# A change to a kernel

A Trainium2 kernel in raw Bass. Each change is traced through the code before it is run; then its result is given, and at the end why.

## The inputs

From the reference program:

~~~python
kernel_name = 'mk_adaln_d1_jaxref_r4_b06c38'
~~~

The reference program's inputs, by name, type and shape:

~~~text
L0_attn_x: float32 [1, 2048, 512]
L0_attn_w_qkv: float32 [512, 1536]
L0_attn_b_qkv: float32 [1536]
L0_attn_w_out: float32 [512, 512]
L0_attn_b_out: float32 [512]
L0_ffn_gate_up_packed: int32 [2816, 64]
L0_ffn_gate_up_scales: float16 [4, 2816]
L0_ffn_down_packed: int32 [512, 176]
L0_ffn_down_scales: float16 [11, 512]
L0_c: float32 [1, 512]
L0_wmod: float32 [512, 3072]
~~~

## The kernel

This version passes the check below. Parts that the changes do not touch are left out, as marked.

~~~python
from contextlib import ExitStack
import concourse.bass as bass
from concourse import mybir
P = 128
S, D, H = 2048, 512, 16
HD = D // H
KT = D // P
C = 512
TC = C // P
NC = S // C
ST = S // P
HG = P // HD
NG = H // HG
NI = 1408
IT = NI // P
GU = 2 * NI
WG = 16
NIB = 8
DN = IT * D // NG
PC = GU + DN
EPS = 1e-5
RMS_EPS = 1e-6
MASKED = -1e30
M_UNIT = 64.0
DOWN_SCALE = 2.0 ** 14
SA, CA, GA, SB, CB, GB = range(6)
F32, F32R = mybir.dt.float32, mybir.dt.float32r
F16, BF16, I32 = mybir.dt.float16, mybir.dt.bfloat16, mybir.dt.int32
ALU = mybir.AluOpType
ACT = mybir.ActivationFunctionType
X = mybir.AxisListType.X
def attention_and_feed_forward(nc, io, keep):
    BR, XR, PR = 3, 3, 4
    BEHIND = 2
    STRIPS = [slice(n * HD, (n + 1) * HD) for n in range(P // HD)]
    ROWM = 3 * HD
    PIECES = 6
    PW = PC // PIECES
    DOWN_PIECES = DN // PW
    STEPS = [TC * (c + 1) for c in range(NC)]
    NSTEP = sum(STEPS)
    ROUND = [(g, c, k) for g in range(NG) for c in range(NC) for k in range(STEPS[c])]
    START = {(g, c): ROUND.index((g, c, 0)) for g in range(NG) for c in range(NC)}
    LAST = NG - 1
    def units(g, c):
        return [(g, c, t, j, b) for t in range(TC) for j in range(HG) for b in range(c + 1)]
    UNIT = [x for g in range(NG) for c in range(NC) for x in units(g, c)]
    AHEAD = 52
    PLAN = [[] for _ in ROUND]
    ROWS_AT = [[] for _ in ROUND]
    for g in range(NG):
        todo = [x for x in UNIT[AHEAD:] if x[0] == g]
        first, end = (0, START[0, 3] - 3) if g == 0 else (START[g - 1, 3] - 2, START[g, 3] - 2)
        for n, x in enumerate(todo):
            at = first + n * (end - first) // len(todo)
            PLAN[at].append(x)
            if x[2:] == (TC - 1, HG - 1, x[1]):
                ROWS_AT[at + 1].append(x[:2])
                assert at + 1 < START[x[:2]]
    ROWS_AT[0] = [x[:2] for x in UNIT[len(units(0, 0)):AHEAD] if x[2:] == (TC - 1, HG - 1, x[1])] + ROWS_AT[0]
    ROW_ORDER = [(0, 0)] + [x for at in ROWS_AT for x in at]
    assert UNIT[len(units(0, 0)) - 1] == units(0, 0)[-1]
    PIECE_ORDER = [(2 * u + s, p) for u in range(NG // 2)
                   for s, p in sorted(((s, p) for s in range(2) for p in range(PIECES)),
                                      key=lambda x: x[1] < PIECES - DOWN_PIECES)]
    NPIECE = len(PIECE_ORDER)
    PIECES_AT = [[] for _ in ROUND]
    PIECE_STEPS = [START[g, c] + k for g, c, ks in
                   ((0, 3, (0, 3, 6, 9)), (1, 1, (0, 2)), (1, 2, (0, 3, 6)), (1, 3, (0, 3, 6, 9)), (2, 1, (0, 2)),
                    (2, 2, (0, 2, 4, 6)), (2, 3, (0, 2, 4, 6, 8))) for k in ks]
    assert len(PIECE_STEPS) == NPIECE
    for n, at in enumerate(PIECE_STEPS):
        PIECES_AT[at].append(n)
    MOD_AT = {}
    for n, i, at in ((2, 0, 6), (3, 0, 8), (4, 1, 8), (5, 2, 8)):
        for f in range(KT):
            MOD_AT[i, at + f] = (*MOD_AT.get((i, at + f), ()), (n, f))
    GATES_AT = START[1, 0]
    WO_AT = {START[LAST, 1]: 0, START[LAST, 1] + 1: 1, START[LAST, 1] + 2: 2, START[LAST, 2]: 3}
    BIAS_AT = START[LAST, 2] + 2
    Y0_AT = START[LAST, 2] + 4
    SPLIT_AT = {START[LAST, 3] - 1: 0, START[LAST, 3]: 1}
    FRONT_AT = {START[LAST, 3] + 1 + 3 * t: t for t in range(TC)}
    DIAGONAL = [at for at, (g, c, k) in enumerate(ROUND) if k >= TC * c]
    MX0 = 1000
    PACE = 2
    DELAY = 2
    COPIED = BEHIND - 1
    FOLD, TURN, SPREAD, SCALE, SEND = (COPIED + n for n in (1, 3, 3, 6, 6))
    LOAD_AT = 6
    def lo(c, k):
        return max(0, k - TC * c) * P
    def bank_width(c, t, b):
        return (t + 1) * P if b == c else C
    LAG = 2
    HB = LAG + 1
    DB = 2
    TILE = [("gu", 0, 1), ("dn", 0), ("gu", 1, 1), ("slot", 0), ("gu", 0, 2), ("gu", 0, 0), ("dn", 1), ("gu", 1, 2),
            ("slot", 1), ("gu", 0, 3), ("gu", 1, 0), ("dn", 2), ("gu", 1, 3), ("dn", 3)]
    ACC_AT = {(1, 1): 0, (1, 2): 1, (2, 0): 2}
    TAIL_AT = {(2, 1): 0, (2, 2): 1, (3, 1): 2, (3, 2): 3}
    SPLIT_Y_AT = {(2, 1): 0, (2, 2): 1}
    PROD_AT = {(3, 0): 0, (3, 1): 1, (4, 0): 2, (4, 1): 3}
    ROOTS_AT = (5, 1)
    NORM_AT = {(6, 1): (0, 1), (6, 2): (2, 3)}
    TAIL_NORM_AT = {(6, 3): 0, (7, 1): 1, (7, 2): 2, (7, 3): 3}
    TP_AT = {(7, 0): 0, (7, 1): 1, (8, 0): 2, (8, 1): 3}
    SPLIT_H_AT = {(8, 1): 0, (8, 2): 1, (9, 1): 2, (9, 2): 3}
    BIAS_ROWS_AT = {1: (0, 1), 2: (2, 3)}
    FINISH_AT = {8: (0, 1), 9: (2, 3)}
    NT = NC * IT
    def d_place(n, s, k):
        return n * (KT - 1) * 2 + (k - 1) * 2 + s
    LO_PARTS = ((0, 2), (2, 5), (5, IT))
    HOME = 18432
    QK = 2 * KT
    QS = 4
    with ExitStack() as ctx:
        def sb(name, offset, shape, dt=F32):
            return nc.alloc_sbuf_tensor_at(name, shape, dt, offset=HOME + offset)
        def sem(name):
            return ctx.enter_context(nc.semaphore(name))
        q_st = [sb("q_st0", 0, [P, HG, S], F16), sb("q_st1", 69632, [P, HG, S], F16)]
        k_st = [sb("k_st0", 187008, [P, HG, S], F16), sb("k_st1", 86016, [P, HG, S], F16)]
        v_g = [sb("v_g0", 16384, [P, ST, P]), sb("v_g1", 102400, [P, ST, P])]
        w_gu_all = sb("w_gu", 24576, [P, KT * GU], F16)
        w_dn_all = sb("w_dn", 47104, [P, IT * D], F32R)
        prob = sb("prob", 110592, [P, PR, HG, C])
        y = sb("y", 155648, [P, 2, C])
        masked_out = [sb("masked_out0", 159744, [P, C]), sb("masked_out1", 163840, [P, C])]
# ... lines 131 to 134 left out
        down_val = sb("down_val", 177152, [P, PW])
        down_scale = sb("down_scale", 179968, [P, PW], F16)
        down_lo = sb("down_lo", 181376, [P, PW], F32R)
        recip = sb("recip", 184192, [P, C])
        gate_rows = sb("gate_rows", 203392, [P, 2, D])
        gab = sb("gab", 207488, [P, D])
        max_part = sb("max_part", 209536, [P, TC * HG, NC])
        row_max = sb("row_max", 209792, [P, TC * HG])
        max16 = sb("max16", 209856, [P, TC * HG], F16)
        ones = sb("ones", 209888, [P, HD])
        shift = sb("shift", 210016, [P, 1], I32)
        full_scale = sb("full_scale", 210048, [P, 1], F16)
        sc16 = sb("sc16", 210080, [P, GU // P * KT], F16)
        sc = sb("sc", 210272, [P, GU // P * KT])
        eps = sb("eps_c", 210624, [P, 2])
# ... lines 150 to 191 left out
        qf = sb("qf", 155648, [P, 2, C])
        qs = sb("qs", 165888, [P, QS, 2, C], F16)
        vf = sb("vf", 174080, [P, 2, D])
        w_gu = w_gu_all[:, :].rearrange("p (k n) -> p k n", k=KT)
# ... lines 196 to 198 left out
        def banks(*names):
            with ExitStack() as stack:
                return [stack.enter_context(nc.psum_tensor(name, [P, C], F32)) for name in names]
        *tp, qk0, qk1, v0, v1 = banks("tp_a0", "tp_a1", "tp_a2", "tp_a3", "qk_ps0", "qk_ps1", "v_ps0", "v_ps1")
        qk_ps, v_ps = [qk0, qk1], [v0, v1]
        *heads_ps, y_ps, sum_ps = banks("mx_ps0", "mx_ps1", "mx_ps2", "sc_ps0", "sc_ps1", "sc_ps2", "y_ps", "sum_ps")
        mx_ps, sc_ps = heads_ps[:XR], heads_ps[XR:]
        f_ps, acc2, acc3, acc1, acc0, a_ps, *d_ps = banks("f_ps", "acc_ps2", "acc_ps3", "acc_ps1", "acc_ps0", "a_ps",
                                                          "d_ps0", "d_ps1")
        acc_ps = [acc0, acc1, acc2, acc3]
        W_SLICES = [slice(0, P), slice(P, D), slice(D, 2 * D), slice(2 * D, 3 * D)]
# ... lines 210 to 214 left out
        qkv_silu_done = sem("silu_done")
        mod_done = sem("mod_done")
        clamp_step = sem("clamp_step")
        masks_set = sem("masks_set")
# ... lines 219 to 235 left out
        qk_lo_done = sem("qk_lo_done")
# ... lines 237 to 240 left out
        MOD_ORDER = [SA, CA, GA, SB, CB, GB]
        UNITS = [("qk", n) for n in range(QK)] + [("v", n) for n in range(TC)]
        def slices_needed(kind, n):
            return 4 if kind == "v" else 1 if n == 0 else 2 if n < KT else 3
        FIRST_UNITS = {1: 14, 2: 14, 3: 24}
        FIRST_AT = {}
        for i, count in FIRST_UNITS.items():
            slots = QK - 1 if i < NC - 1 else len(UNITS)
            for at in range(slots):
                done = sum(FIRST_UNITS[n] for n in range(1, i))
                FIRST_AT[i, at] = UNIT[done + count * at // slots:done + count * (at + 1) // slots]
        ROW_PLACE = 4
        X_AT = QK - 1
        first_loaded = [sem(f"first_loaded{c}") for c in range(NC)]
        v_first_loaded = [sem(f"v_first_loaded{c}") for c in range(NC)]
        q_loaded = [sem(f"q_loaded{s}") for s in range(2)]
        k_loaded = [sem(f"k_loaded{s}") for s in range(2)]
        v_loaded = [sem(f"v_loaded{s}") for s in range(2)]
        packed_loaded = [sem(f"packed_loaded{n}") for n in range(2)]
        shift_loaded = sem("shift_loaded")
        wo_loaded = sem("wo_loaded")
        wo_split = sem("wo_split")
        scale_loaded = sem("scale_loaded")
        down_scaled = sem("down_scaled")
        down_hi_done = sem("down_hi_done")
        down_lo_done = sem("down_lo_done")
        down_out = sem("down_out")
        consts = sem("consts_b")
        units_loaded = [sem(f"units_loaded{s}") for s in range(2)]
        mx_ready = sem("mx_ready")
        mx_free = sem("mx_free")
        row_max_done = sem("row_max_done")
        max16_done = sem("max16_done")
        sc_ready = sem("sc_ready")
        rows_read = sem("rows_read")
        prob_ready = sem("prob_ready")
        prob_cut = sem("prob_cut")
        step_done = sem("step_done")
        y_copied = sem("y_copied")
        sums_copied = sem("sums_copied")
        sums_out = sem("sums_out")
        folded_loaded = sem("folded_loaded")
        recip_done = sem("recip_done")
        recip_out = sem("recip_out")
        recip_loaded = sem("recip_loaded")
        gates_sent = sem("gates_sent")
        gates_loaded = sem("gates_loaded")
        gate_scaled = sem("gate_scaled")
        y_done = sem("y_done")
        y_out = [sem(f"y_out{n}") for n in range(2)]
        shifted = sem("shifted")
        masked = sem("masked")
        full_scale_set = sem("full_scale_set")
        decoded = sem("decoded")
        scales_loaded = sem("scales_loaded")
        b_loaded = sem("b_loaded")
        lo_loaded = [sem(f"lo_loaded{n}") for n in range(len(LO_PARTS))]
        consts_c = sem("consts_c")
        scaled = sem("scaled")
        gab_done = sem("gab_done")
        y_loaded = sem("y_loaded")
        x_loaded = [sem(f"x_loaded_c{n}") for n in range(3)]
# ... lines 303 to 337 left out
        FIRST_BANKS = (f_ps, acc_ps[2], acc_ps[3], acc_ps[1])
        def is_last_tile(n):
            return n == NT - 1
        def front_bank(i, t):
            return FIRST_BANKS[t % (TC - 1)] if i == 0 else f_ps
        def turn_bank(i, f):
            return FIRST_BANKS[f] if i == 0 else f_ps
        def row_tile(i, t):
            return x1[i % 3][:, t, :]
        @block.sync
        def _(sp):
            sp.dma_start(k_st[0][ROWM:ROWM + 1, :, :], io["minus_unit"]).then_inc(units_loaded[0], 16)
            sp.dma_start(shift[:, :], io["shifts"]).then_inc(shift_loaded, 16)
            def projections():
                for started in (*qk_out, *v_out):
                    sp.sem_inc(started, 1)
                def load_first(i):
                    cols = slice(i * C, (i + 1) * C)
                    if i == 0:
                        sp.wait_ge(w_lo_done, len(W_SLICES))
                    sp.wait_ge(qk_out[0], 32 * i + 33)
                    for stack, tile, parts in ((k_st[0], KT, (0, 1, 0)), (q_st[0], 0, (0, 0, 1))):
                        for n, part in enumerate(parts):
                            sp.dma_start(stack[n * HD:(n + 1) * HD, :, cols],
                                         io["qk_parts"][tile, part].rearrange("(j d) s -> d j s", j=HG)[:, :, cols])\
                              .then_inc(first_loaded[i], 16)
                def load_values(i):
                    for n in range(2):
                        sp.wait_ge(v_out[n], 32 * i + 33)
                    sp.dma_start(v_g[0][:, i * TC:(i + 1) * TC, :],
                                 io["v_rows"][i * C:(i + 1) * C, 0:P].rearrange("(t p) d -> p t d", p=P))\
                      .then_inc(v_first_loaded[i], 16)
                def load_x(i):
                    sp.dma_start(qkv_xs[:, :, :], io["x"][bass.ds(i * C, C), :]
                                 .rearrange("(t p) d -> p t d", p=P)).then_inc(qkv_x_loaded, 16)
# ... lines 373 to 399 left out
            projections()
            sp.wait_ge(mod_done, 6)
            sp.dma_start(io["gate_row"].rearrange("g (f p) -> p g f", p=P), keep["gates"][:, :, :],
                         allow_slow_non_contiguous=True).then_inc(gates_sent, 16)
# ... lines 404 to 408 left out
            def fold(n):
                sp.wait_ge(sums_copied, n + 2)
                sp.dma_start(io["sums_row"][:, :], sums_sb[0:P:HD, :]).then_inc(sums_out, 16)
                sp.wait_ge(sums_out, 16 * n + 16)
                sp.dma_start(folded[:, :], io["sums_row"].rearrange("j (i e) -> (j i) e", i=HD)).then_inc(folded_loaded, 16)
            def spread(n):
                sp.wait_ge(recip_done, n + 1)
                sp.dma_start(io["recip_row"].rearrange("j (i e) -> (j i) e", i=HD), folded[:, :]).then_inc(recip_out, 16)
                sp.wait_ge(recip_out, 16 * n + 16)
                sp.wait_ge(y_done, n + 1)
                sp.dma_start(recip[:, :],
                             io["recip_row"].rearrange("j (a e) -> j a e", a=1).to_broadcast([HG, HD, C]))\
                  .then_inc(recip_loaded, 16)
            def load_y(i):
                sp.wait_ge(tp_done, i * KT)
                sp.dma_start(xy[:, :, :], io["y_cols"][:, i * C:(i + 1) * C]
                             .rearrange("(f p) s -> p f s", p=P)).then_inc(y_loaded, 16)
            def load_x(i):
                sp.dma_start(x1[i % 3][:, :, :], io["x"][i * C:(i + 1) * C, :]
                             .rearrange("(t p) d -> p t d", p=P)).then_inc(x_loaded[i % 3], 16)
            def tail(i):
                for t in range(TC):
                    if (i, t) == (NC - 1, TC - 1):
                        sp.wait_ge(last_row_out, 1)
                    else:
                        sp.wait_ge(out_ready, i * TC + t + 1)
                    sp.dma_start(io["out"][i * C + t * P:i * C + (t + 1) * P, :], rows_out[:, t, :]).then_inc(out_sent, 16)
# ... lines 436 to 466 left out
        def _(pool):
# ... lines 468 to 474 left out
            def values(n):
                return code[:, n % 2, :].bitcast(F16).rearrange("p (w h) -> p w h", h=2)[:, :, 1]
            def down_count(n):
                return n // (2 * PIECES) * (2 * DOWN_PIECES) + n % (2 * PIECES)
            def unpack(n):
                g, p = PIECE_ORDER[n]
                pool.wait_ge(masked, n + 1)
                nc.gpsimd.tensor_tensor(w_gu_all[:, g * GU + p * PW:g * GU + (p + 1) * PW], values(n),
                                        full_scale[:, :].to_broadcast([P, PW]), ALU.mult).then_inc(decoded, 1)
# ... lines 484 to 502 left out
            def load_scale(d):
                pool.dma_start(down_scale[:, :], io["down_scales"][d * PW:(d + 1) * PW].partition_broadcast(P))\
                    .then_inc(scale_loaded, 16)
            def load_piece(n):
                if n >= 2:
                    pool.wait_ge(masked, n - 1)
                g, p = PIECE_ORDER[n]
                pool.dma_start(packed[:, n % 2, :], io["packed"][g, :, p * PW:(p + 1) * PW])\
                    .then_inc(packed_loaded[n % 2], 16)
            def send(n):
                pool.wait_ge(y_done, n + 2)
                g, c = divmod(n, NC)
                pool.dma_start(io["y_cols"][g * P:(g + 1) * P, c * C:(c + 1) * C], y[:, c % 2, :])\
                    .then_inc(y_out[n % 2], 16)
            def gate_out_weights(k):
                if k == 0:
                    pool.wait_ge(wo_loaded, 16)
                    pool.wait_ge(gates_loaded, 16)
                nc.gpsimd.tensor_tensor(wo_stage[:, k, :], wo_stage[:, k, :], gate_rows[:, 0, :], ALU.mult)\
                  .then_inc(wo_split, 1)
                pool.wait_ge(wo_split, 3 * k + 1)
                nc.gpsimd.tensor_copy(wo_hi[:, k, :], wo_stage[:, k, :]).then_inc(wo_split, 1)
                pool.wait_ge(wo_split, 3 * k + 2)
                nc.gpsimd.tensor_tensor(wo_lo[:, k, :], wo_stage[:, k, :], wo_hi[:, k, :].bitcast(F32),
                                        ALU.subtract).then_inc(wo_split, 1)
            def add_bias(i, tiles):
                if 0 in tiles:
                    pool.wait_ge(gab_done, 1)
                    pool.wait_ge(x_loaded[i % 3], i // 3 * 16 + 16)
                for t in tiles:
                    nc.gpsimd.tensor_tensor(row_tile(i, t), row_tile(i, t), gab[:, :], ALU.add)\
                      .then_inc(bias_added, 1)
            def hidden(n):
                pool.wait_ge(silu_done, n + 1)
                pool.wait_ge(d_read, DB + d_place(n, 1, KT - 1) + 1)
                nc.gpsimd.tensor_tensor(h1[:, n % 2, :], h1[:, n % 2, :], gu[:, n % 2, 1, :], ALU.mult)\
                  .then_inc(h1_done, 1)
            def low(n):
                pool.wait_ge(h1_hi_done, n + 1)
                nc.gpsimd.tensor_tensor(h1_lo[:, n % HB, :], h1[:, n % 2, :], h1_hi[:, n % HB, :].bitcast(F32),
                                        ALU.subtract).then_inc(h1_lo_done, 1)
            def finish(i, tiles):
                for t in tiles:
                    pool.wait_ge(normed, i * TC + t + 1)
                    nc.gpsimd.tensor_tensor(rows_out[:, t, :], rows_out[:, t, :], row_tile(i, t), ALU.add)\
                      .then_inc(out_ready, 1)
            OVER = [n for n in range(NG * NC - NC, NG * NC) if START[LAST, n % NC] + STEPS[n % NC] + SEND >= len(ROUND)]
# ... lines 550 to 586 left out
            def cut(at):
                a = lo(*ROUND[at][1:])
                pool.wait_ge(prob_ready, HG * at + HG + 1)
                block = prob[:, at % PR, :, a:a + P]
                nc.gpsimd.affine_select(out=block, in_=block, compare_op=ALU.is_ge, fill=0.0, base=0,
                                        pattern=[[0, HG], [1, P]], channel_multiplier=-1).then_inc(prob_cut, 1)
            load_scale(0)
            load_piece(0)
            load_piece(1)
            for at in range(len(ROUND)):
                if at in DIAGONAL:
                    cut(at)
                for (g, c), start in START.items():
                    if at == start + STEPS[c] + SEND:
                        send(g * NC + c)
                for n in PIECES_AT[at]:
                    if n + 2 < NPIECE:
                        load_piece(n + 2)
                    if n % (2 * PIECES) < 2 * DOWN_PIECES:
                        unpack_down(n)
                    else:
                        unpack(n)
                if at in WO_AT:
                    gate_out_weights(WO_AT[at])
                if at == BIAS_AT:
                    add_bias(0, range(TC))
            pool.wait_ge(step_done, NG * NSTEP + NSTEP + PR)
            pool.wait_ge(down_out, 16 * NG * DOWN_PIECES)
            for (a, b), loaded in zip(LO_PARTS, lo_loaded):
                pool.dma_start(w_dn_lo[:, a:b, :], io["w_dn_lo"].rearrange("p (t o) -> p t o", t=IT)[:, a:b, :])\
                  .then_inc(loaded, 16)
            feed_forward()
        @block.scalar
        def _(act):
            act.sem_inc(prob_ready, 1)
            act.sem_inc(y_copied, 1)
            act.sem_inc(sums_copied, 1)
            act.sem_inc(a_read, 1)
            entry = [0]
            def rows(g, c):
                act.wait_ge(sc_ready, entry[0] + 1)
                for j in range(HG):
                    nc.scalar.copy(q_st[g % 2][ROWM:ROWM + 1, j, c * C:(c + 1) * C],
                                   sc_ps[entry[0] % BR][j * HD:j * HD + 1, :]).then_inc(rows_read, 1)
                entry[0] += 1
            def exponentials(at, g, c, k):
                for j in range(HG):
                    act.wait_ge(sc_ready, entry[0] + 1)
                    if j == 0:
                        act.wait_ge(step_done, at + NSTEP + 1)
                    nc.scalar.activation(prob[:, at % PR, j, lo(c, k):C], sc_ps[entry[0] % BR][:, lo(c, k):C],
                                         ACT.Exp).then_inc(prob_ready, 1)
                    entry[0] += 1
            def copy_out(g, c):
                n = g * NC + c
                act.wait_ge(step_done, START[g, c] + STEPS[c] + NSTEP + PR)
                if n >= 2:
                    act.wait_ge(y_out[n % 2], 16 * (n // 2))
                nc.scalar.copy(y[:, c % 2, :], y_ps[:, :]).then_inc(y_copied, 1)
                if n:
                    act.wait_ge(sums_out, 16 * n)
                nc.scalar.copy(sums_sb[:, :], sum_ps[:, :]).then_inc(sums_copied, 1)
            def deviation(i):
                act.wait_ge(mv_done, i * TC + TC)
                nc.scalar.activation(rstd[:, 0, :], mv[:, :, 1], ACT.Sqrt, bias=eps[:, 0:1]).then_inc(sd_done, 1)
            def modulate(i, f):
                act.wait_ge(tp_done, i * KT + f + 1)
                nc.scalar.activation(ht[:, f, :], turn_bank(i, f)[:, :], ACT.Identity,
                                     bias=keep["ffn_mod"][:, 0, f:f + 1],
                                     scale=keep["ffn_mod"][:, 1, f:f + 1]).then_inc(ht_done, 1)
            def first_sum(n, s):
                act.wait_ge(h1_done, max(n, 1))
                act.wait_ge(a_ready, 2 * n + s + 1)
                nc.scalar.activation(gu[:, n % 2, s, :], a_ps[:, :], ACT.Copy,
                                     scale=sc_gu[:, s * IT + n % IT, 0:1]).then_inc(a_read, 1)
            def silu(n):
                act.wait_ge(d_read, DB + d_place(n, 0, KT - 1) + 1)
                act.wait_ge(h1_lo_done, max(n, 1))
                nc.scalar.activation(h1[:, n % 2, :], gu[:, n % 2, 0, :], ACT.Silu).then_inc(silu_done, 1)
            def high(n):
                if is_last_tile(n):
                    act.wait_ge(last_h1_done, 1)
                else:
                    act.wait_ge(h1_done, n + 2)
                nc.scalar.activation(h1_hi[:, n % HB, :], h1[:, n % 2, :], ACT.Copy).then_inc(h1_hi_done, 1)
            def acc_out(i, t):
                if i and t == 0:
                    act.wait_ge(out_sent, i * (16 * TC))
                act.wait_ge(acc_ready, i * TC + t + 1)
                nc.scalar.copy(rows_out[:, t, :], acc_ps[t][:, :]).then_inc(acc_copied, 1)
            def square_rows(i, t):
                act.wait_ge(acc_copied, i * TC + t + 1)
                if t:
                    act.wait_ge(rows_squared, i * TC + t)
                nc.scalar.activation(squares[:, :], rows_out[:, t, :], ACT.Square,
                                     accum_out=sq[:, t:t + 1]).then_inc(rows_squared, 1)
            def root(i):
                act.wait_ge(rows_squared, i * TC + TC)
                nc.scalar.activation(rms[:, 0, :], sq[:, :], ACT.Sqrt, bias=eps[:, 1:2], scale=DOWN_SCALE ** 2 / D)\
                  .then_inc(rms_done, 1)
# ... lines 687 to 719 left out
            def load(g, n):
                s = g % 2
                act.wait_ge(step_done, (g - 1) * NSTEP + NSTEP + PR)
                if n == 6:
                    act.dma_start(v_g[s][:, :, :], io["v_rows"][:, g * P:(g + 1) * P].rearrange("(t p) d -> p t d", p=P))\
                      .then_inc(v_loaded[s], 16)
                else:
                    stack, tile, parts, loaded = ((k_st, g + KT, (0, 1, 0), k_loaded),
                                                  (q_st, g, (0, 0, 1), q_loaded))[n % 2]
                    act.dma_start(stack[s][n // 2 * HD:(n // 2 + 1) * HD, :, :],
                                 io["qk_parts"][tile, parts[n // 2]].rearrange("(j d) s -> d j s", j=HG))\
                      .then_inc(loaded[s], 16)
            def projections():
# ... lines 733 to 737 left out
                def load_mod(n):
                    act.dma_start(mod_w[:, n % 2, :, :], io["wmod"][MOD_ORDER[n]].rearrange("f p k -> p f k"))\
                       .then_inc(mod_loaded[n % 2], 16)
# ... lines 741 to 745 left out
                def deviation(i):
                    act.wait_ge(qkv_mv_done, i * TC + TC)
                    nc.scalar.activation(qkv_rstd[:, 0, :], qkv_mv[:, :, 1], ACT.Sqrt, bias=qkv_eps[:, :]).then_inc(qkv_sd_done, 1)
                def modulate(i, tiles=range(KT)):
                    for f in tiles:
                        act.wait_ge(qkv_tp_done, i * KT + f + 2)
                        act.wait_ge(qkv_h_lo_done, i * KT + 1)
                        nc.scalar.activation(qkv_ht[:, f, :], tp[f][:, :], ACT.Identity, bias=mods[:, SA, f:f + 1],
                                             scale=mods[:, CA, f:f + 1]).then_inc(qkv_ht_done, 1)
                act.wait_ge(const_done, 1)
                deviation(0)
                def high_weights(n):
                    act.wait_ge(w_loaded[n], 16)
                    nc.scalar.activation(w_hi[:, :, W_SLICES[n]], w_stage[:, :, W_SLICES[n]], ACT.Copy).then_inc(w_hi_done, 1)
                high_weights(0)
                high_weights(1)
                act.wait_ge(mod_done, 2)
                modulate(0)
                high_weights(2)
# ... lines 765 to 767 left out
                def chunk(i, more):
                    for n in range(QK):
# ... lines 770 to 776 left out
                        nc.scalar.activation(qf[:, n % 2, :], qk_ps[n % 2][:, :], ACT.Identity,
                                             bias=bias_qk[:, n:n + 1],
                                             scale=HD ** -0.5 if n < KT else 1.0).then_inc(qk_evac, 1)
                        if i in (1, 2) and n == 1:
                            act.wait_ge(mod_done, i + 2)
                            load_mod(i + 3)
                        if not more and n == ROW_PLACE + 1:
# ... lines 784 to 790 left out
            for at, (g, c, k) in enumerate(ROUND):
                if at == 1:
                    act.dma_start(k_st[1][ROWM:ROWM + 1, :, :], io["minus_unit"]).then_inc(units_loaded[1], 16)
                exponentials(at, g, c, k)
                if g + 1 < NG and LOAD_AT <= at - g * NSTEP < LOAD_AT + 7 * PACE and (at - LOAD_AT) % PACE == 0:
# ... lines 796 to 817 left out
        def _(dve):
# ... lines 819 to 824 left out
            def decode(n, half):
                if half == 0:
                    dve.wait_ge(packed_loaded[n % 2], 16 * (n // 2) + 16)
                    nc.vector.tensor_scalar(packed[:, n % 2, :], packed[:, n % 2, :], shift[:, :], 3,
                                            ALU.logical_shift_left, ALU.arith_shift_right).then_inc(shifted, 1)
                else:
                    dve.wait_ge(shifted, n + 1)
                    dve.wait_ge(decoded, n + 1)
                    nc.vector.tensor_scalar(code[:, n % 2, :], packed[:, n % 2, :], 0x8E000000 - 2 ** 32, None,
                                            ALU.bitwise_and).then_inc(masked, 1)
            unit, chunks = [0], [0]
            def maxima(todo):
                for g, c, t, j, b in todo:
# ... lines 838 to 842 left out
                    if b == c:
                        if n >= 2:
                            dve.wait_ge(mx_free, n - 1 + MX0 + XR)
                        nc.vector.tensor_tensor_reduce(masked_out[n % 2][:, 0:w], mx_ps[n % XR][:, 0:w], causal[:, C - w:C],
                                                       1.0, MASKED, ALU.add, ALU.max,
                                                       max_part[:, t * HG + j, b:b + 1]).then_inc(mx_free, 1)
                    else:
                        nc.vector.reduce_max(max_part[:, t * HG + j, b:b + 1], mx_ps[n % XR][:, 0:w], X)\
# ... lines 851 to 859 left out
            def invert_sums(n):
                dve.wait_ge(folded_loaded, 16 * (n + 1))
                nc.vector.reciprocal(folded[:, :], folded[:, :]).then_inc(recip_done, 1)
            def scale_heads(n):
                dve.wait_ge(recip_loaded, 16 * (n + 1))
                dve.wait_ge(y_copied, n + 2)
                nc.vector.tensor_tensor(y[:, n % NC % 2, :], y[:, n % NC % 2, :], recip[:, :], ALU.mult).then_inc(y_done, 1)
            def gates():
                dve.wait_ge(gates_loaded, 16)
                dve.wait_ge(b_loaded, 16)
                dve.wait_ge(scales_loaded, 16)
                nc.vector.tensor_tensor(gab[:, :], gab[:, :], gate_rows[:, 0, :], ALU.mult).then_inc(gab_done, 1)
                nc.vector.tensor_scalar(gate_rows[:, 1, :], gate_rows[:, 1, :], DOWN_SCALE, None, ALU.mult)\
                  .then_inc(gate_scaled, 1)
                nc.vector.tensor_copy(sc[:, :], sc16[:, :]).then_inc(scaled, 1)
            def split_y(i, t):
                if t == 0:
                    dve.wait_ge(y_loaded, i * 16 + 16)
                dve.wait_ge(prod_ready, i * TC + max(0, t - 1) + 1)
                cols = slice(t * P, (t + 1) * P)
                nc.vector.tensor_copy(y_hi[:, t % 2, :, :], xy[:, :, cols]).then_inc(y_hi_done, 1)
                dve.wait_ge(y_hi_done, i * TC + t + 1)
                nc.vector.tensor_tensor(y_lo[:, t % 2, :, :], xy[:, :, cols], y_hi[:, t % 2, :, :].bitcast(F32),
                                        ALU.subtract).then_inc(y_lo_done, 1)
            def residual(i, t):
                dve.wait_ge(prod_ready, i * TC + t + 2)
                dve.wait_ge(bias_added, i * TC + t + 1)
                nc.vector.tensor_tensor(row_tile(i, t), row_tile(i, t), front_bank(i, t)[:, :], ALU.add)\
                  .then_inc(x1_done, 1)
            def statistics(i, t):
                dve.wait_ge(x1_done, i * TC + t + 2)
                dve.sem_inc(rows_seen, 1)
                nc.vector.bn_stats(stats[:, t, :], row_tile(i, t)).then_inc(stats_done, 1)
                dve.wait_ge(stats_done, i * TC + t + 1)
                dve.sem_inc(rows_seen, 1)
                nc.vector.bn_aggr(mv[:, t, :], stats[:, t, :]).then_inc(mv_done, 1)
            def normalize(i, tiles):
                if 0 in tiles:
                    dve.wait_ge(sd_done, i + 1)
                    nc.vector.reciprocal(rstd[:, 1, :], rstd[:, 0, :]).then_inc(rstd_done, 1)
                    dve.wait_ge(rstd_done, i + 1)
                    dve.wait_ge(y_lo_done, i * TC + TC)
                for t in tiles:
                    nc.vector.tensor_scalar(xy[:, t, :], row_tile(i, t), mv[:, t, 0:1], rstd[:, 1, t:t + 1],
                                            ALU.subtract, ALU.mult).then_inc(xn_done, 1)
            def split_h(i, f):
                dve.wait_ge(ht_done, i * KT + f + 1)
                nc.vector.tensor_copy(h_hi[i % 2][:, f, :], ht[:, f, :]).then_inc(h_hi_done, 1)
                dve.wait_ge(h_hi_done, i * KT + f + 1)
                nc.vector.tensor_tensor(h_lo[i % 2][:, f, :], ht[:, f, :], h_hi[i % 2][:, f, :],
                                        ALU.subtract).then_inc(h_lo_done, 1)
            def add_group(n, s, k):
                m = d_place(n, s, k)
                dve.wait_ge(d_ready, m + 1)
                if k == 1:
                    dve.wait_ge(a_read, 2 * n + s + 2)
                else:
                    dve.wait_ge(d_read, DB + d_place(n, s, k - 1) + 1)
                nc.vector.scalar_tensor_tensor(out=gu[:, n % 2, s, :], in0=d_ps[m % DB][:, :],
                                               scalar=sc_gu[:, s * IT + n % IT, k:k + 1], in1=gu[:, n % 2, s, :],
                                               op0=ALU.mult, op1=ALU.add).then_inc(d_read, 1)
            def tail_norm(i, t):
                if t == 0:
                    dve.wait_ge(rms_done, i + 1)
                    nc.vector.reciprocal(rms[:, 1, :], rms[:, 0, :]).then_inc(rms_inv, 1)
                    dve.wait_ge(rms_inv, i + 1)
                nc.vector.scalar_tensor_tensor(out=rows_out[:, t, :], in0=rows_out[:, t, :], scalar=rms[:, 1, t:t + 1],
                                               in1=gate_rows[:, 1, :], op0=ALU.mult, op1=ALU.mult).then_inc(normed, 1)
            def hidden_last(n):
                dve.wait_ge(silu_done, n + 1)
                dve.wait_ge(d_read, DB + d_place(n, 1, KT - 1) + 1)
                nc.vector.tensor_tensor(h1[:, n % 2, :], h1[:, n % 2, :], gu[:, n % 2, 1, :], ALU.mult)\
                  .then_inc(last_h1_done, 1)
                dve.wait_ge(h1_hi_done, n + 1)
                nc.vector.tensor_tensor(h1_lo[:, n % HB, :], h1[:, n % 2, :], h1_hi[:, n % HB, :].bitcast(F32),
                                        ALU.subtract).then_inc(last_h1_lo_done, 1)
            def rows_last(i):
                dve.wait_ge(out_sent, i * (16 * TC))
                for t in range(TC):
                    dve.wait_ge(rms_done, i + t + 1)
                    nc.vector.reciprocal(rms[:, 1, t:t + 1], rms[:, 0, t:t + 1]).then_inc(rms_inv, 1)
                    dve.wait_ge(rms_inv, i + t + 1)
                    nc.vector.scalar_tensor_tensor(out=rows_out[:, t, :], in0=acc_ps[t][:, :], scalar=rms[:, 1, t:t + 1],
                                                   in1=gate_rows[:, 1, :], op0=ALU.mult, op1=ALU.mult)\
                      .then_inc(normed, 1)
                dve.wait_ge(normed, i * TC + TC)
                nc.vector.tensor_tensor(rows_out[:, TC - 1, :], rows_out[:, TC - 1, :], row_tile(i, TC - 1), ALU.add)\
                  .then_inc(last_row_out, 1)
# ... lines 948 to 976 left out
            def projections():
# ... lines 978 to 980 left out
                def statistics(i, t):
                    if i == 0:
                        dve.wait_ge(x0_loaded[t], 16)
                    elif t == 0:
                        dve.wait_ge(qkv_x_loaded, i * 16)
                    nc.vector.bn_stats(qkv_stats[:, t, :], qkv_xs[:, t, :]).then_inc(qkv_stats_done, 1)
                    dve.wait_ge(qkv_stats_done, i * TC + t + 1)
                    dve.sem_inc(stats_seen, 1)
                    nc.vector.bn_aggr(qkv_mv[:, t, :], qkv_stats[:, t, :]).then_inc(qkv_mv_done, 1)
                def normalize(i):
                    dve.wait_ge(qkv_sd_done, i + 1)
                    nc.vector.reciprocal(qkv_rstd[:, 1, :], qkv_rstd[:, 0, :]).then_inc(qkv_rstd_done, 1)
                    dve.wait_ge(qkv_rstd_done, i + 1)
                    dve.wait_ge(qkv_tp_done, i * KT + 1)
                    for t in range(TC):
                        nc.vector.tensor_scalar(qkv_xn[:, t, :], qkv_xs[:, t, :], qkv_mv[:, t, 0:1], qkv_rstd[:, 1, t:t + 1],
                                                ALU.subtract, ALU.mult).then_inc(qkv_xn_done, 1)
                def split_h(i, tiles=range(KT)):
                    if i > 1:
                        dve.wait_ge(qk_ready, (i - 1) * QK + 1)
                        dve.wait_ge(v_ready, (i - 1) * TC + 1)
                    for f in tiles:
                        dve.wait_ge(qkv_ht_done, i * KT + f + 2)
                        nc.vector.tensor_copy(qkv_h_hi[:, i % 2, f, :], qkv_ht[:, f, :]).then_inc(qkv_h_hi_done, 1)
                        dve.wait_ge(qkv_h_hi_done, i * KT + f + 1)
                        nc.vector.tensor_tensor(qkv_h_lo[:, i % 2, f, :], qkv_ht[:, f, :], qkv_h_hi[:, i % 2, f, :].bitcast(F32),
                                                ALU.subtract).then_inc(qkv_h_lo_done, 1)
                def low_weights(n):
                    dve.wait_ge(w_hi_done, n + 1)
                    nc.vector.tensor_tensor(w_lo[:, :, W_SLICES[n]], w_stage[:, :, W_SLICES[n]],
                                            w_hi[:, :, W_SLICES[n]].bitcast(F32), ALU.subtract).then_inc(w_lo_done, 1)
                products = [0]
                def modulation(n, f):
# ... lines 1014 to 1025 left out
                    if m in (CA, CB):
                        nc.vector.tensor_scalar(mods[:, m, :], mods[:, m, :], 1.0, None, ALU.add).then_inc(mod_done, 1)
                    elif m in (GA, GB):
                        g = 0 if m == GA else 1
# ... lines 1030 to 1039 left out
                        nc.vector.scalar_tensor_tensor(out=keep["gates"][:, g, :], in0=mods[:, m, :], scalar=-1.0,
                                                       in1=absg[:, g, :], op0=ALU.add, op1=ALU.mult)\
                          .then_inc(mod_done, 1)
                    else:
                        nc.vector.tensor_scalar(mods[:, m, :], mods[:, m, :], 1.0, None, ALU.mult).then_inc(mod_done, 1)
                    if m in (SB, CB):
                        dve.wait_ge(mod_done, n + 1)
                        nc.vector.tensor_copy(keep["ffn_mod"][:, m - SB, :], mods[:, m, :]).then_inc(clamp_step, 1)
                        products[0] += 1
# ... lines 1049 to 1063 left out
                def chunk(i, more):
                    for at, (kind, n) in enumerate(UNITS):
                        if kind == "qk":
# ... lines 1067 to 1070 left out
                            nc.vector.tensor_tensor(qs[:, n % QS, 1, :], qf[:, n % 2, :], qs[:, n % QS, 0, :],
                                                    ALU.subtract).then_inc(qk_lo_done, 1)
                        else:
                            dve.wait_ge(v_ready, i * TC + n + 2)
                            dve.wait_ge(v_out[n % 2], i * (16 * TC // 2) + 16 * (n // 2) + 1)
# ... lines 1076 to 1082 left out
                        if more and at in (QK, QK + 1):
                            split_h(i + 1, (0, 1) if at == QK else (2, 3))
                        for n_mod, f in MOD_AT.get((i, at), ()):
                            modulation(n_mod, f)
# ... lines 1087 to 1090 left out
            for at in range(len(ROUND)):
# ... lines 1092 to 1096 left out
                for part in range(KT):
                    a, b = len(todo) * part // KT, len(todo) * (part + 1) // KT
                    maxima(todo[a:b])
                    for (g, c), start in START.items():
                        if at == start + STEPS[c] + TURN and part == 0:
                            invert_sums(g * NC + c)
                        if at == start + STEPS[c] + SCALE and part == 0:
                            scale_heads(g * NC + c)
                    for n in PIECES_AT[at] if part % 2 == 0 else []:
                        decode(n, part // 2)
                if at in FRONT_AT:
# ... lines 1108 to 1120 left out
        def _(pe):
            pe.sem_inc(step_done, NSTEP + PR)
            pe.sem_inc(prod_ready, 1)
            unit, exps, copies = [0], [0], [0]
            readers = []
            def unit_scores(x):
                g, c, t, j, b = x
# ... lines 1128 to 1130 left out
                q0 = c * C + t * P
                pe.wait_ge(mx_free, MX0 + n + 1)
                for m, strip in enumerate(STRIPS):
                    last = nc.tensor.matmul(mx_ps[bank][strip, 0:w], q_st[s][0:ROWM, j, q0 + m * HD:q0 + (m + 1) * HD],
                                            k_st[s][0:ROWM, j, b * C:b * C + w], start=True, stop=True,
                                            tile_position=(0, m * HD))
                last.then_inc(mx_ready, 1)
                unit[0] += 1
            def wait_free():
                if len(readers) >= BR:
                    pe.wait_ge(*readers[-BR])
            def maxima(todo):
                for x in todo:
                    g = x[0]
                    if g == 0 and (unit[0] == AHEAD or x[2:] == (0, 0, 0)):
                        pe.wait_ge(first_loaded[x[1]], 96)
                    if g == 1 and x[1:] == (0, 0, 0, 0):
                        pe.wait_ge(units_loaded[1], 16)
                    if g and x[1:] == (0, 0, 0, 0):
                        pe.wait_ge(q_loaded[g % 2], 48 * ((g - 1) // 2 + 1))
                        pe.wait_ge(k_loaded[g % 2], 48 * ((g - 1) // 2 + 1))
                    unit_scores(x)
            def rows(g, c):
                pe.wait_ge(max16_done, ROW_ORDER.index((g, c)) + 1)
                bank = sc_ps[len(readers) % BR]
                wait_free()
                copies[0] += 1
                readers.append((rows_read, HG * copies[0]))
                for j in range(HG):
                    for t in range(TC):
                        last = nc.tensor.matmul(bank[j * HD:j * HD + 1, t * P:(t + 1) * P],
                                                max16[:, t * HG + j:t * HG + j + 1], keep["ident16"][:, :],
                                                start=True, stop=True, tile_position=(0, j * HD))
                last.then_inc(sc_ready, 1)
            def scores(g, c, k, heads):
                a, s = lo(c, k), g % 2
                for j in heads:
                    bank = sc_ps[len(readers) % BR]
                    wait_free()
                    if k == 0 and j == 0:
                        pe.wait_ge(rows_read, HG * (ROW_ORDER.index((g, c)) + 1))
                    exps[0] += 1
                    readers.append((prob_ready, exps[0] + 1))
                    for m, strip in enumerate(STRIPS):
                        last = nc.tensor.matmul(bank[strip, a:C],
                                                k_st[s][0:ROWM + 1, j, k * P + m * HD:k * P + (m + 1) * HD],
                                                q_st[s][0:ROWM + 1, j, c * C + a:(c + 1) * C],
                                                start=True, stop=True, tile_position=(0, m * HD))
                    last.then_inc(sc_ready, 1)
            def values_product(at):
                g, c, k = ROUND[at]
                a = lo(c, k)
                pe.wait_ge(prob_ready, HG * at + HG + 1)
                if at in DIAGONAL:
                    pe.wait_ge(prob_cut, DIAGONAL.index(at) + 1)
                if g == 0 and k == 0:
                    pe.wait_ge(v_first_loaded[c], 16)
                elif k == c == 0:
                    pe.wait_ge(v_loaded[g % 2], (g - 1) // 2 * 16 + 16)
                if at == 0:
                    pe.wait_ge(v_evac, NC * TC + 2)
                if k == 0:
                    pe.wait_ge(y_copied, g * NC + c + 1)
                for j in range(HG):
                    nc.tensor.matmul(y_ps[j * HD:(j + 1) * HD, a:C], v_g[g % 2][:, k, j * HD:(j + 1) * HD],
                                     prob[:, at % PR, j, a:C], start=(k == 0), stop=(k == STEPS[c] - 1),
                                     tile_position=(0, j * HD))
            def sums(at):
                g, c, k = ROUND[at]
                a = lo(c, k)
                if k == 0:
                    pe.wait_ge(sums_copied, g * NC + c + 1)
                for j in range(HG):
                    last = nc.tensor.matmul(sum_ps[j * HD:(j + 1) * HD, a:C], ones[:, :],
                                            prob[:, at % PR, j, a:C], start=(k == 0), stop=(k == STEPS[c] - 1),
                                            tile_position=(0, j * HD))
                last.then_inc(step_done, 1)
            def out_product(i, t):
# ... lines 1209 to 1222 left out
            def transposes(i, f):
                if f == 0:
                    pe.wait_ge(x1_done, i * TC + TC + 1)
                    pe.wait_ge(xn_done, i * TC + TC)
                elif turn_bank(i, f) is f_ps:
                    pe.wait_ge(ht_done, i * KT + f)
                for t in range(TC):
                    last = nc.tensor.transpose(turn_bank(i, f)[:, t * P:(t + 1) * P], xy[:, t, f * P:(f + 1) * P], ident[:, :])
                last.then_inc(tp_done, 1)
            def group_sum(n, s, k):
                i, o = divmod(n, IT)
                cols = slice((s * IT + o) * P, (s * IT + o + 1) * P)
                if o == s == 0:
                    pe.wait_ge(h_lo_done, i * KT + k + 1)
                if k:
# ... lines 1238 to 1242 left out
                    out, ready = d_ps[m % DB], d_ready
                else:
                    pe.wait_ge(a_read, 2 * n + s + 1)
                    out, ready = a_ps, a_ready
# ... lines 1247 to 1249 left out
            def down(n, r):
                i, t = divmod(n, IT)
                if r == 0:
                    if is_last_tile(n):
                        pe.wait_ge(last_h1_lo_done, 1)
                    else:
                        pe.wait_ge(h1_lo_done, n + 2)
                if t == 0 and i:
                    pe.wait_ge(acc_copied, (i - 1) * TC + r + 1)
                for (a, _), loaded in zip(LO_PARTS, lo_loaded):
                    if (n, r) == (a, 0):
                        pe.wait_ge(loaded, 16)
                toks = slice(r * P, (r + 1) * P)
                nc.tensor.matmul(acc_ps[r][:, :], h1_hi[:, n % HB, toks], w_dn[:, t, :], start=(t == 0), stop=False)
                nc.tensor.matmul(acc_ps[r][:, :], h1_hi[:, n % HB, toks], w_dn_lo[:, t, :], start=False, stop=False)
# ... lines 1265 to 1286 left out
            def projections():
# ... lines 1288 to 1290 left out
                def transposes(i):
                    pe.wait_ge(qkv_xn_done, i * TC + TC)
                    for f in range(KT):
                        pe.wait_ge(qkv_ht_done, i * KT + 1)
                        for t in range(TC):
                            last = nc.tensor.transpose(tp[f][:, t * P:(t + 1) * P], qkv_xn[:, t, f * P:(f + 1) * P],
                                                       keep["ident"][:, :])
                        last.then_inc(qkv_tp_done, 1)
                def project(i, kind, n):
# ... lines 1300 to 1305 left out
                    for f in range(KT):
# ... lines 1307 to 1319 left out
                        for m, (stat, mov) in enumerate(parts):
                            last = nc.tensor.matmul(out[:, :], stat, mov, start=(f == 0 and m == 0),
                                                    stop=(f == KT - 1 and m == 2))
                    last.then_inc(qk_ready if kind == "qk" else v_ready, 1)
                def chunk(i, more):
                    for u, (kind, n) in enumerate(UNITS):
# ... lines 1326 to 1369 left out
def adaln_layer(nc, io):
    with ExitStack() as ctx:
        def sb(name, shape, dt=F32):
            return ctx.enter_context(nc.sbuf_tensor(name, shape, dt))
# ... lines 1374 to 1378 left out
        io["w_dn_lo"] = nc.dram_tensor("w_dn_lo", [P, IT * D], F32R, kind="Internal").ap()
        for name, shape, dt in (("qk_parts", [2 * KT, 2, P, S], F16), ("v_rows", [S, D], F32), ("y_cols", [D, S], F32),
                                ("gate_row", [2, D], F32),
                                ("sums_row", [HG, C], F32), ("recip_row", [HG, C], F32)):
            io[name] = nc.dram_tensor(name, shape, dt, kind="Internal").ap()
        attention_and_feed_forward(nc, io, keep)
def kernel(L0_attn_x, L0_attn_w_qkv, L0_attn_b_qkv, L0_attn_w_out, L0_attn_b_out, L0_ffn_gate_up_packed,
# ... lines 1386 to 1389 left out
    def nibble_order(n):
        return np.arange(n).reshape(n // P, WG, NIB).transpose(0, 2, 1).reshape(n)
# ... lines 1392 to 1397 left out
    arrays = {
# ... lines 1399 to 1407 left out
        "packed": np.tile(np.concatenate([gu, dn], axis=2), (1, NIB, 1)),
# ... lines 1409 to 1414 left out
    io = {k: nc.dram_tensor(f"in_{k}", v.shape, mybir.dt.from_np(v.dtype), kind="ExternalInput").ap()
          for k, v in arrays.items()}
    io["out"] = nc.dram_tensor("out_0", (S, D), F32, kind="ExternalOutput").ap()
# ... lines 1418 to 1423 left out
~~~

## The check

Each version is built for the chip and then run in the instruction-level simulator with its race detector on. The run must end, and the outputs must be finite and agree with the reference within bounds. A version can fail by a data race, a semaphore race, a deadlock, NaN or inf, wrong values, a read of memory that it has not written, or a refusal by the build. The simulator fills memory that was never written with NaN and refuses most reads of bytes that still belong to an earlier tile.

## Change 1, to the kernel above

~~~diff
--- before.py
+++ after.py
@@ -50,7 +50,7 @@
     ROWS_AT = [[] for _ in ROUND]
     for g in range(NG):
         todo = [x for x in UNIT[AHEAD:] if x[0] == g]
-        first, end = (0, START[0, 3] - 3) if g == 0 else (START[g - 1, 3] - 2, START[g, 3] - 2)
+        first, end = (0, START[0, 3] - 4) if g == 0 else (START[g - 1, 3] - 4, START[g, 3] - 4)
         for n, x in enumerate(todo):
             at = first + n * (end - first) // len(todo)
             PLAN[at].append(x)
@@ -272,7 +272,9 @@
         row_max_done = sem("row_max_done")
         max16_done = sem("max16_done")
         sc_ready = sem("sc_ready")
-        rows_read = sem("rows_read")
+        rows_copied = sem("rows_copied")
+        rows_landed = sem("rows_landed")
+        row_stage = sb("row_stage", 169984, [P, C], F16)
         prob_ready = sem("prob_ready")
         prob_cut = sem("prob_cut")
         step_done = sem("step_done")
@@ -624,10 +626,16 @@
             act.sem_inc(a_read, 1)
             entry = [0]
             def rows(g, c):
+                n = ROW_ORDER.index((g, c))
+                if n == 0:
+                    act.wait_ge(mod_done, 6)
+                else:
+                    act.wait_ge(rows_landed, 16 * n)
                 act.wait_ge(sc_ready, entry[0] + 1)
-                for j in range(HG):
-                    nc.scalar.copy(q_st[g % 2][ROWM:ROWM + 1, j, c * C:(c + 1) * C],
-                                   sc_ps[entry[0] % BR][j * HD:j * HD + 1, :]).then_inc(rows_read, 1)
+                nc.scalar.copy(row_stage[0:P - HD + 1, :], sc_ps[entry[0] % BR][0:P - HD + 1, :]).then_inc(rows_copied, 1)
+                act.wait_ge(rows_copied, n + 1)
+                act.dma_start(q_st[g % 2][ROWM:ROWM + 1, :, c * C:(c + 1) * C],
+                              row_stage[0:P:HD, :]).then_inc(rows_landed, 16)
                 entry[0] += 1
             def exponentials(at, g, c, k):
                 for j in range(HG):
@@ -1155,7 +1163,7 @@
                 bank = sc_ps[len(readers) % BR]
                 wait_free()
                 copies[0] += 1
-                readers.append((rows_read, HG * copies[0]))
+                readers.append((rows_copied, copies[0]))
                 for j in range(HG):
                     for t in range(TC):
                         last = nc.tensor.matmul(bank[j * HD:j * HD + 1, t * P:(t + 1) * P],
@@ -1168,7 +1176,7 @@
                     bank = sc_ps[len(readers) % BR]
                     wait_free()
                     if k == 0 and j == 0:
-                        pe.wait_ge(rows_read, HG * (ROW_ORDER.index((g, c)) + 1))
+                        pe.wait_ge(rows_landed, 16 * (ROW_ORDER.index((g, c)) + 1))
                     exps[0] += 1
                     readers.append((prob_ready, exps[0] + 1))
                     for m, strip in enumerate(STRIPS):
~~~

### Trace

1. The diff by hunk.
 - `first, end`: g=0 now ends at `START[0, 3] - 4`; later groups run from `START[g - 1, 3] - 4` to `START[g, 3] - 4`. This moves `PLAN` and `ROWS_AT`.
 - Semaphores: `rows_read` goes; `rows_copied` and `rows_landed` come, plus `row_stage`, [P, C] F16, offset 169984.
 - ACT `rows`: four one-row copies into `q_st` become one 97-partition copy into `row_stage` and one DMA into row `ROWM` of `q_st`. New waits on `mod_done`, `rows_landed` and `rows_copied`.
 - PE `rows`: the bank reader is `(rows_copied, copies[0])`.
 - PE `scores`: waits `rows_landed` at 16 per entry.

2. Schedule. `STEPS` = 4, 8, 12, 16, `NSTEP` = 40, and the START values of g=0 are 0, 4, 12, 24. Group 0 has 160 units, 108 of them beyond `AHEAD` = 52, spread over 0..20. Unit 95 ends (0,2): n=43 gives at=7 and rows at 8, below START 12. The last, n=107, gives at=19 and rows at 20, below 24. Group 1 has first=20, end=60: (1,0) ends at n=15, at=23, rows 24 < 40; (1,3) has rows 60 < 64. Every printed assert holds.

3. Does g=1 now start too early for its loads? ACT's `load` runs at steps 6, 8, ..., 18 for g+1=1, and PE's first g=1 unit, at 20, waits `q_loaded` and `k_loaded` at 48. For g=2 the loads are at 46..58 and the units start at 60. The waits protect the reads, and the loads have been issued by then.

4. Rows (0,3) and the first g=1 units now share step 20. Before, rows were at 21 and the g=1 units at 22. For later groups the old formula already put both at `START[g, 3] - 2`. The order inside a step lies in left-out lines of the PE loop, so it is not settled here.

5. Semaphore counts. Entry n waits `rows_landed` ≥ 16n, copies, waits `rows_copied` ≥ n+1, then sends the DMA. One row DMA is in flight at a time, so the Trainium skill's warning about two DMAs sharing a semaphore does not apply. `scores` waits 16·(index+1): 16 for (0,0), 32 for the next, 256 for the sixteenth. Reuse of `row_stage` by the next entry is ordered by `rows_landed`. PE frees the bank on `rows_copied`, which counts one per entry as `copies[0]` does.

6. Deadlock? `mod_done` 6 comes from the DVE modulation n=5 at `(2, 8 + f)`, f up to 3, thus within chunk 2. Its weights are loaded by ACT's `load_mod(5)` at i=2, n=1. If rows(0,0) is issued in the last chunk, nothing waits in a circle on printed lines.

7. Operands. The copy starts at partition 0 and reads 97 partitions of PSUM; ACT may read PSUM, and it writes F16 to SBUF. The matmuls write only partitions 0, 32, 64 and 96, so the other rows hold earlier contents. `sc_ps0` stands where `tp_a3` stood in the bank list, and transposes filled that bank; `sc_ps1` and `sc_ps2` stand on the `qk_ps` banks, filled by projections. Those rows are finite and are never sent. The DMA takes `row_stage[0:P:HD, :]`, shape [4, 512], to a [1, 4, 512] destination: 2048 elements each. Whether the builder accepts the unequal rank is not shown; it stays a smaller risk.

8. Who else owns bytes 169984..171007? `qs = sb("qs", 165888, [P, QS, 2, C], F16)` holds 4·2·512·2 = 8192 bytes, to 174080, where `vf` starts. One slot is 2048 bytes and half a slot 1024. 169984 - 165888 = 4096, so `row_stage` is exactly `qs[:, 2, 0, :]`: the high half of tiles n=2 and n=6 in every chunk.

9. When does rows(0,0) run? `ROW_ORDER` sets (0,0) apart, and `ROWS_AT[0]` takes only units from `len(units(0, 0))` = 16 on, so the main loop's plan does not issue it. `ROW_PLACE = 4` and ACT's `if not more and n == ROW_PLACE + 1` point to the last chunk, n=5. The body of that branch is left out, but no other printed place remains for it inside ACT's projections.

10. Is `qs` slot 2 idle at that moment? In chunk 3, tile 2 has been split into it and is being sent to `qk_parts` by DMA; tile 6 will be split into it after n=5. The only new guard is `mod_done` ≥ 6, which chunk 2 already satisfies. It orders ACT after the DVE's modulation of chunk 2, not after chunk 3's splits or sends. The other waits, `sc_ready` and `rows_landed`, do not show that tile 2's send has completed.

11. Can an ACT wait close it by program order? ACT's evacuation for n=5 writes `qf` slot 1, whose reuse concerns the splits of tile 3. That can at most show that tile 2 has been split, not that its DMA has read the slot; for that the DMA page of the Trainium skill gives the completion semaphore. In the other direction, DVE's subtraction for tile 6 reads `qs[:, 2, 0, :]`, and the writer of that half has no printed wait on `rows_copied` or `rows_landed`, both of which are waited on only by ACT and PE.

12. Both sides are therefore unordered: ACT's write against the outgoing DMA of tile 2, and tile 6's high half against the row DMA that reads the staged row. If the bytes were overwritten in fact, the damage would reach `qk_parts` or the max row, but the detector meets the unordered access first.

13. Later phase: `packed`, `code`, `sums_sb` and `folded` are declared in left-out lines, so their overlap with `row_stage` cannot be determined.

14. Weighing: the schedule and counts close. `row_stage` over `qs[:, 2, 0, :]` while the last chunk still uses `qs` stays open and does not depend on luck of timing for a detector. The rank mismatch in the DMA is possible only. The forecast is a data race during the last projection chunk.

Verdict before the run: it fails with a data race (chance of passing: 14 in 100).

### Result

The version failed with a data race.

~~~text
RaceCondition: Single-core race (core 0)
WRITE(row_stage_129) without proper synchronization with prior op READ(qs_127) that updates qk_out2 to 113, but this WRITE only waited on qk_out2 >= 97. The prior op is SDMA packets on HWDGE queue of SP (qSPDynamicHW) engines 0,1,2,3,4,5,6,7,8,9,10,11,12,13,14,15 (#71 on engine 0).
Prior Instruction I-260 :  SP DMACopy wait:S[qk_lo_done]>=28 out=[dt.float16@qk_parts_set+1050112:[[2048, 128], [262144, 2], [1, 512]]] in=[dt.float16@qs_127_set+2048:[[4096, 128], [512, 2], [1, 512]]] queue=qSPDynamicHW mode=Copy oob_is_err=True cce_op=AluOpType.bypass single_packet=False ant_dge_precooked=True  update:S[qk_out2]+=16
Current Instruction I-1334 : ACT TensorCopy wait:S[sc_ready]>=1 out=[dt.float16@row_stage_129_set:[[512, 97], [1, 512]]] in=[dt.float32@sc_ps0_set:[[512, 97], [1, 512]]]  update:S[rows_copied]++1
~~~

## Trying a fix

Steps 8 to 12 found this: `row_stage` lies on `qs[:, 2, 0, :]`. ACT's I-1334 writes it with only `qk_out2` >= 97 behind it, while SP's I-260 reads that slot and raises `qk_out2` to 113. The repair gives `row_stage` the bytes of one write-only `masked_out` buffer.

~~~diff
--- before.py
+++ after.py
@@ -128,5 +128,5 @@
         prob = sb("prob", 110592, [P, PR, HG, C])
         y = sb("y", 155648, [P, 2, C])
-        masked_out = [sb("masked_out0", 159744, [P, C]), sb("masked_out1", 163840, [P, C])]
+        masked_out = [sb("masked_out", 163840, [P, C])] * 2
         causal = sb("causal", 161792, [P, C])
         sums_sb = sb("sums_sb", 153600, [P, C])
@@ -275,5 +275,5 @@
         rows_copied = sem("rows_copied")
         rows_landed = sem("rows_landed")
-        row_stage = sb("row_stage", 169984, [P, C], F16)
+        row_stage = sb("row_stage", 159744, [P, C], F16)
         prob_ready = sem("prob_ready")
         prob_cut = sem("prob_cut")
@@ -850,6 +850,6 @@
                     w = bank_width(c, t, b)
                     if b == c:
-                        if n >= 2:
-                            dve.wait_ge(mx_free, n - 1 + MX0 + XR)
+                        if n:
+                            dve.wait_ge(mx_free, n + MX0 + XR)
                         nc.vector.tensor_tensor_reduce(masked_out[n % 2][:, 0:w], mx_ps[n % XR][:, 0:w], causal[:, C - w:C],
                                                        1.0, MASKED, ALU.add, ALU.max,
~~~

`row_stage` takes 159744 to 160768, past the end of `qf` and before `qs`. `masked_out` keeps one buffer; waiting for `mx_free` at `n + MX0 + XR` completes all n earlier units, so its overwrites are ordered without a circular wait. The remaining risk is a left-out tensor on either range, in the last projection chunk or when feed-forward buffers take over near step 143. The built program already accepted the row DMA, so a pass is likelier than not. Chance of passing: 77 in 100.

The patched version read memory that it had not written, or went out of bounds.

~~~text
RuntimeError: Attempt to read data for psum tensor sc_ps0 (id: 12) accessed memory that's potentially conflicting with
  - tp_a3 (line 201, 
~~~

### A second try, on top of the first

The first fault is gone: `row_stage` raises no race, and one that it hid shows. The message, cut after "line 201", refuses a read through `sc_ps0` of bytes still held by `tp_a3`, the fourth bank. PE's `rows` writes one row per head, partitions 0, 32, 64 and 96, over four column blocks. Change 1 replaced the four one-row copies by a read of `0:P - HD + 1`, 97 partitions; 93 of them were not written as `sc_ps0`. Step 7 expected finite old contents, but the check refuses the read itself. Every row that the copy covers has to be written first. Broadcasting each `max16` column over `HD` stationary columns fills the whole strip `j * HD` to `(j + 1) * HD` and keeps the single copy; four one-row copies would give it up.

~~~diff
--- before.py
+++ after.py
@@ -1167,6 +1167,7 @@
                 for j in range(HG):
                     for t in range(TC):
-                        last = nc.tensor.matmul(bank[j * HD:j * HD + 1, t * P:(t + 1) * P],
-                                                max16[:, t * HG + j:t * HG + j + 1], keep["ident16"][:, :],
+                        last = nc.tensor.matmul(bank[j * HD:(j + 1) * HD, t * P:(t + 1) * P],
+                                                max16[:, t * HG + j:t * HG + j + 1].to_broadcast([P, HD]),
+                                                keep["ident16"][:, :],
                                                 start=True, stop=True, tile_position=(0, j * HD))
                 last.then_inc(sc_ready, 1)
~~~

Four strips of 32 rows and four blocks of 128 columns cover the bank, so each of the 97 copied rows is written, and rows 0, 32, 64 and 96 keep their values. Waits and counts do not change. New is a stationary operand with step 0, which the builder might refuse. A left-out buffer under the new `row_stage` place could still race later in the run. Both seem less likely than a pass. Chance of passing: 73 in 100.

The patched version passed the check.

The pass confirms that the three hunks of the first try and the broadcast work together; none was tested alone, and the patched version was not run on a chip. The overlap with `qs` is cured, and the copy reads written rows. The spare `masked_out` buffer is given up: each masked maximum now waits for all earlier units. That `mx_free` starts at `MX0 + XR`, and that the new bytes are free, rests on left-out lines.

## Why change 1 failed

The race rule comes from the message, and the DMA page of the Trainium skill agrees: only the full semaphore count shows that a DMA has finished. `qk_out[2]` starts at 1 and gains 16 per send, so six sends of slot 2 through chunk 2 bring it to the count that was waited for, and the seventh belongs to chunk 3. A chip could be harmed too, since ACT could overwrite the slot while the DMA still reads it and corrupt `qk_parts` (not run).

The second fault has its own rule, given by the check: a read of a bank may cover only bytes written under the tensor's present name, even where the extra values are never used. On this second fault the broadcast only satisfies the check: the 93 extra rows are never sent, and the rows that are sent keep their values. The original kernel kept both rules: it copied straight into `q_st` with no staging buffer, and each copy read one row that the matmuls had written.

The trace in hindsight. The forecast was right. Steps 8 and 10 decided it: the overlap with `qs[:, 2, 0, :]`, and a guard that stops at chunk 2. Step 9 placed the first rows entry in chunk 3 from left-out lines, and the message bears out that chunk.

Step 7 saw that the 97-partition copy reads rows left from `tp_a3`, but weighed only whether they are finite and sent; the check refuses the read itself, which the first fault had hidden. Its rank doubt is settled for the builder, since the same DMA stands in the patched version, which passed. The second pair, tile 6's split against the staged row, was not reported, and the patched version no longer has the staged row in `qs`. Steps 4 and 13 also rested on left-out lines.

To carry over. When a change adds a buffer at a fixed address, compare its byte range with every buffer live at any time from its first write to its last read, and for a ring slot check that the writer is ordered, by its own wait or through another engine, after the full completion count of the last DMA that reads that slot. When a copy is widened, check that every row it now reads was written under that tensor's name.
